# A change to a kernel

A Trainium2 kernel in raw Bass. Each change is traced through the code before it is run; then its result is given, and at the end why.

## The inputs

From the reference program:

~~~python
kernel_name = 'mk_metaformer_d1_conv_nchw256_r2_008c9d'
~~~

The reference program's inputs, by name, type and shape:

~~~text
x: float32 [4, 128, 32, 32]
L0_conv_qkv_cmp_w: float32 [128, 384]
L0_conv_qkv_cmp_b: float32 [384]
L0_conv_qkv_slc_w: float32 [128, 384]
L0_conv_qkv_slc_b: float32 [384]
L0_conv_cmpk_w1: float32 [2048, 256]
L0_conv_cmpk_b1: float32 [256]
L0_conv_cmpk_w2: float32 [256, 128]
L0_conv_cmpk_b2: float32 [128]
L0_conv_cmpv_w1: float32 [2048, 256]
L0_conv_cmpv_b1: float32 [256]
L0_conv_cmpv_w2: float32 [256, 128]
L0_conv_cmpv_b2: float32 [128]
L0_conv_pos_embed: float32 [1, 16, 128]
L0_conv_win_qkv_w: float32 [128, 384]
L0_conv_win_qkv_b: float32 [384]
L0_conv_win_proj_w: float32 [128, 128]
L0_conv_win_proj_b: float32 [128]
L0_conv_win_bias_table: float32 [169, 4]
L0_conv_proj_cmp_w: float32 [128, 128]
L0_conv_proj_cmp_b: float32 [128]
L0_conv_proj_slc_w: float32 [128, 128]
L0_conv_proj_slc_b: float32 [128]
L0_conv_gate_w1: float32 [128, 32]
L0_conv_gate_b1: float32 [32]
L0_conv_gate_w2: float32 [32, 3]
L0_conv_gate_b2: float32 [3]
L0_ffn_Wr: float32 [128, 8]
L0_ffn_br: float32 [8]
L0_ffn_ln_g: float32 [8, 128]
L0_ffn_ln_b: float32 [8, 128]
L0_ffn_W1: float32 [8, 128, 512]
L0_ffn_b1: float32 [8, 512]
L0_ffn_W2: float32 [8, 512, 128]
L0_ffn_b2: float32 [8, 128]
~~~

## The kernel

This version passes the check below. Parts that the changes do not touch are left out, as marked.

~~~python
import concourse.bass as bass
from concourse import mybir
import itertools
import math
from contextlib import ExitStack
F32 = mybir.dt.float32
U32 = mybir.dt.uint32
ALU = mybir.AluOpType
ACT = mybir.ActivationFunctionType
AX = mybir.AxisListType
B, C, H, W = 4, 128, 32, 32
N = H * W
NT = N // 128
HT = NT // 2
HEADS, HD = 4, 32
# ... lines 16 to 19 left out
NB = NBH * NBH
# ... lines 21 to 27 left out
NQ = 4
QTOK = N // NQ
# ... lines 30 to 35 left out
E, HF = 8, 512
# ... lines 37 to 42 left out
PSLOT = 6
O_LAG = 6
PW_LAG, OW_LAG = 2, 3
W_EARLY = 2
SEL_SP = 8
# ... lines 48 to 102 stand in the diff
        plan[name] = (bank, uses[bank])
        uses[bank] += 1
    def around(banks):
        turn = itertools.cycle(banks)
        def fill(*names):
            for name in names:
                put(next(turn), name)
        return fill
    def scores(s, t, b):
        for k in range(2):
            put(2 * (t % 2) + k, f"S{s}{t}{'ab'[k]}@{b}")
    def turned(s, t, b):
        for k in range(2):
            put(4 + k, f"T{s}{t}{'ab'[k]}@{b}")
# ... lines 117 to 121 left out
    for b in range(B):
# ... lines 123 to 147 left out
        for t in range(NT + F_LAG):
# ... lines 149 to 152 left out
            if t == 0 and h < B:
                put(6, f"mv@{h}")
            if t == T_LAG - 1:
                put(7, f"vt@{b}")
            if t == O_LAG:
                put(7, f"zs0@{b}")
            if t == O_LAG + 1:
                put(7, f"Os0@{b}")
            if t == NT and h < B:
                put(0, f"gh@{h}")
            if t == NT + 1 and h < B:
                put(1, f"zs1@{b}")
                put(7, f"k2@{h}")
            if t == NT + 2 and h < B:
                put(2, f"qc0@{h}")
                put(3, f"qc1@{h}")
                put(6, f"pj0@{b}")
            if t == NT + 1 and h == B:
# ... lines 171 to 178 stand in the diff
            put(5, f"pj1@{b}")
            put(4, f"Os1@{b}")
            scores("c", 0, h)
    b = B - 1
    late(f"pj1@{b}", f"Os1@{b}", *expert_names(STEP_OS))
    for k in range(STEP_OS + 1, NSTEP):
        if k == STEP_TT:
            late(f"tt0@{b}", f"tt1@{b}")
        if k == STEP_RT:
            late(f"rt@{b}")
        if k == STEP_RK:
            late(f"rk@{b}")
# ... lines 191 to 199 stand in the diff
    return ([f"fh{k}"] if 0 <= k - H_LAG < NALL else []) + [f"fx{k}"]
def compressed_extras(b, t):
    h, prev = b + 1, b - 1
# ... lines 203 to 224 left out
def build(nc, x, wqkv_c, wqkv_s, wqkv_w, w1k, w1v, w2k, w2v, gate_w1, gate_w2, projs, wr, fw1, fw2, fb1,
          fgb, fb2, bias_tab, cols_d, rows_d, ident_d, bias_d, before_d, pad_d, xs_d, z_d, t_d, out):
    plan, fills = psum_plan()
    with ExitStack() as ctx:
        def sb(name, shape, dt=F32):
            return ctx.enter_context(nc.sbuf_tensor(name, shape, dt))
# ... lines 231 to 246 left out
        before = sb("before", [128, 128])
        ones = sb("ones", [128, 128])
        wbias = sb("wbias", [128, 2, 2, 2 * WTOK])
        cols = sb("cols", [128, NCOL])
        rows = sb("rows", [128, NROW])
# ... lines 252 to 255 left out
        def col(name, p0=0, p1=128):
            return cols[p0:p1, COL[name]:COL[name] + 1]
# ... lines 258 to 275 left out
        hk = sb("hk", [128, 2, NB])
# ... lines 277 to 292 left out
        PT = R[:, 0:2 * HEADS * PSLOT * 128].rearrange("p (a h n) -> p a h n", a=2, h=HEADS)
# ... lines 294 to 309 left out
        g_cmp, g_win = wx_room[:, 0:N], wx_room[:, N:2 * N]
# ... lines 311 to 321 left out
        def xrow(n):
            return ring_slot(n, ROW, XRING, xrow_room, XROOM, qwT)
        def yrow(n):
            return ring_slot(n, C, XRING, xhatT[:, :, :].rearrange("p r c -> p (r c)"), YROOM,
                             xblk[:, :, :].rearrange("p k s -> p (k s)"))
# ... lines 327 to 342 stand in the diff
        xo = [x_tok[k][:, :, :].rearrange("p t c -> p (t c)") for k in range(2)]
        stats = sb("stats", [128, NT, 6])
        mv = sb("mv", [128, NT, 2])
# ... lines 346 to 375 left out
        cum = sb("cum", [128, NT + 1, E])
# ... lines 377 to 394 left out
        max_ready, prob_ready = sem("max_ready"), sem("prob_ready")
# ... lines 396 to 405 left out
        pay_ready, pay2_ready, scattered = sem("pay_ready"), sem("pay2_ready"), sem("scattered")
        dve_done = sem("dve_done")
        table_step, tail_ready, table_in = sem("table_step"), sem("tail_ready"), sem("table_in")
        tab_columns = sem("tab_columns")
        pad_in, t_in = sem("pad_in"), sem("t_in")
        xrow_in = [sem(f"xrow_in{i}") for i in range(XRING)]
        wx_ready = sem("wx_ready")
        y_out = [sem(f"y_out{i}") for i in range(XRING)]
# ... lines 414 to 439 left out
        def last_of_batch(b):
            return b in (SPLIT - 1, B - 1)
# ... lines 442 to 446 left out
        def _(sp):
            sp.dma_start(x_sb[:, :], x[0, :, :]).then_inc(x_in, 16)
            sp.dma_start(ident[:, :], ident_d).then_inc(const_in, 16)
            sp.dma_start(cols[:, :], cols_d).then_inc(const_in, 16)
            sp.dma_start(rows[:, :], rows_d[0, :].partition_broadcast(128)).then_inc(const_in, 16)
# ... lines 452 to 462 left out
            sp.dma_start(qkvs_sb[:, :], wqkv_s).then_inc(tail_in, 16)
            sp.dma_start(proj_sb[:, :, :], projs.rearrange("a p n -> p a n")).then_inc(tail_in, 16)
# ... lines 465 to 473 stand in the diff
                if b + 2 < B:
                    sp.wait_ge(*filled(f"xt1@{b + 1}"))
# ... lines 476 to 479 left out
                for i in range(SEL_SP):
                    idx = sp.value_load(topc[0:1, i:i + 1], min_val=0, max_val=NBLK - 1)
                    sp.dma_start(xg[:, i, :], xblk[:, bass.ds(idx, 1), :].rearrange("p a s -> p (a s)")).then_inc(xg_in, 16)
# ... lines 483 to 491 left out
                    sp.wait_ge(*filled(f"xt1@{b + 1}"))
                    sp.dma_start(b2_all, fb2[0, :].partition_broadcast(128)).then_inc(table_in, 16)
# ... lines 494 to 508 stand in the diff
                if n >= XRING:
                    sp.wait_ge(*row_stored(n - XRING))
# ... lines 511 to 518 stand in the diff
                for q in range(2):
                    for j in range(2):
                        sp.dma_start(zz[b % 2][j][:, 512 * q:512 * q + 512],
# ... lines 522 to 529 stand in the diff
                if n == NTILE[0]:
# ... lines 531 to 546 stand in the diff
        @block.gpsimd
        def _(pool):
# ... lines 549 to 563 left out
            def second_inverse_root(k, b):
                inverse_root(k)
                pool.wait_ge(rstd_ready, k + 1)
                gp.tensor_tensor(var2[:, 0, :], rstd[:, :], mv[:, :, 1], ALU.mult).then_inc(rstd2_step, 1)
                pool.wait_ge(rstd2_step, 5 * b + 1)
                gp.tensor_tensor(var2[:, 1, :], var2[:, 0, :], rstd[:, :], ALU.mult).then_inc(rstd2_step, 1)
                pool.wait_ge(rstd2_step, 5 * b + 2)
                gp.tensor_scalar(var2[:, 0, :], var2[:, 1, :], EPS_T, None, ALU.add).then_inc(rstd2_step, 1)
# ... lines 572 to 574 left out
                gp.tensor_tensor(var2[:, 1, :], rstd2[:, :], rstd[:, :], ALU.mult).then_inc(rstd2_step, 1)
# ... lines 576 to 599 left out
            def windows(b):
                for g in range(NGRP + 1):
                    if g < NGRP:
# ... lines 603 to 605 left out
                        gp.tensor_tensor(v, v, nmw[0:np_, g % 3, 0:n].unsqueeze(2).to_broadcast([np_, n, WTOK]),
                                         ALU.add).then_inc(wsub_ready, 1)
                    if g >= 1:
# ... lines 609 to 612 left out
                        gp.tensor_tensor(v, v, rZw[0:np_, k, 0:n].unsqueeze(2).to_broadcast([np_, n, WTOK]),
                                         ALU.mult).then_inc(wprob_ready, 1)
                    if g in (3, 4):
# ... lines 616 to 618 left out
                        for i in range(SEL_SP + n * (g - 3), SEL_SP + n * (g - 2)):
                            idx = pool.value_load(topc[0:1, i:i + 1], min_val=0, max_val=NBLK - 1)
                            last = gp.tensor_copy(xg[:, i, :], xblk[:, bass.ds(idx, 1), :].rearrange("p a s -> p (a s)"))
                        last.then_inc(xg_ready, 1)
            def scatter_row(b, k, t):
# ... lines 624 to 628 left out
                gp.indirect_dma_start(xs_d, bass.IndirectOffsetOnAxis(pos[:, NT * k + t:NT * k + t + 1], 0),
                                      pay[:, k, t, :], None).then_inc(scattered, 16)
# ... lines 631 to 637 stand in the diff
                return ROWS_EARLY if b == B - 2 else 0
            def expert_step(k):
                n = k - Y_LAG
                if not 0 <= n < NALL:
# ... lines 642 to 644 left out
                gp.indirect_dma_start(z_d, bass.IndirectOffsetOnAxis(xrow(n)[:, C + 1:C + 2].bitcast(U32), 0),
                                      yrow(n), None).then_inc(y_out[n % XRING], 16)
# ... lines 647 to 686 left out
        def _(act):
            sc = nc.scalar
            def copy_out(name, dst, src=None, bias=None, scale=1.0):
                act.wait_ge(*filled(name))
                src = bank(name) if src is None else src
# ... lines 692 to 708 left out
            def window_queries(b, i):
                dst, n = wparts(qwT, i)
# ... lines 711 to 720 left out
            def window_keys(h, i):
                name = f"kw{i}@{h}"
                act.wait_ge(*filled(name))
                for k, (mask, bias) in enumerate((("even", "bk_we"), ("odd", "bk_wo"))):
                    dst, n = wparts(kbdw[:, k, :], i)
# ... lines 726 to 744 left out
            def gate_hidden(h):
                name = f"gh@{h}"
                act.wait_ge(*filled(name))
                sc.activation(gh[:, 0:QTOK], bank(name)[:, 0:QTOK], ACT.Gelu, bias=col("gate_b1")).then_inc(read_sem(name), 1)
# ... lines 749 to 751 left out
            def exps(b, s, t, m):
                act.wait_ge(max_ready, b * 2 * NT + (NT if s == "s" else 0) + t + 1)
# ... lines 754 to 760 left out
            def second_chunk(b, s, t, m1):
                name = f"T{s}{t}b@{b}"
                act.wait_ge(*filled(name))
                dst = PT[0:m1, 1, :, 128 * (t % PSLOT):128 * (t % PSLOT) + 128]
                src = bank(name)[0:m1, :].rearrange("p (h n) -> p h n", h=HEADS)
                if s == "c":
                    sc.activation(dst, src, ACT.Copy, accum_out=impacc[0:m1, 1, t:t + 1]).then_inc(read_sem(name), 1)
                else:
                    sc.activation(dst, src, ACT.Copy).then_inc(read_sem(name), 1)
# ... lines 770 to 870 left out
            def selected_tiles(b):
                h = b + 1
                for t in range(NT + F_LAG):
# ... lines 874 to 892 left out
                    if t == STEP_AT - 1 and h == B:
                        act.wait_ge(ffn_in, 16 * (HC + 3))
                        act.wait_ge(*copied("tb0"))
# ... lines 896 to 929 left out
            def last_seam_and_experts(b):
                for k in range(STEP_OS, NSTEP):
                    if k == STEP_TT:
# ... lines 933 to 944 stand in the diff
            act.wait_ge(const_in, 48)
            opening()
# ... lines 947 to 951 left out
        @block.vector
        def _(dve):
# ... lines 954 to 959 stand in the diff
            ve.tensor_scalar(bq_scaled[:, :], cols[:, COL["bq_c"]:COL["bq_c"] + 2], SCALE, None, ALU.mult).then_inc(bq_ready, 1)
            ve.tensor_copy(dest[:, :], cols[:, COL_DEST:COL_DEST + 2 * NT]).then_inc(dest_ready, 1)
# ... lines 962 to 966 left out
            def row_sums(src, tiles=range(NT), started=None):
                for t in tiles:
                    last = ve.bn_stats(stats[:, t, :], src[:, t, :])
# ... lines 970 to 972 left out
            def row_variances(eps):
# ... lines 974 to 977 left out
                ve.tensor_scalar(vpe[:, :], mv[:, :, 1], eps, None, ALU.add).then_inc(var_ready, 1)
# ... lines 979 to 985 left out
            def window_keys(h, i):
                name = f"kw{i}@{h}"
                dve.wait_ge(*filled(name))
                for k, mask in enumerate(("even", "odd")):
                    dst, n = wparts(kbdw[:, k, :], i)
                    last = ve.tensor_scalar(dst, bank(name)[:, 0:n], col("bk_w"), col(mask), ALU.add, ALU.mult)
                last.then_inc(read_sem(name), 1)
            def compressed_values_and_gates(h):
                name = f"gv@{h}"
                dve.wait_ge(*filled(name))
                for j in range(NT // NQ):
                    at_ = 2 * C + 3 * NQ * j
# ... lines 998 to 1000 left out
                ve.tensor_tensor(v_sb[0:M1, 1, :], bank(name)[0:M1, C:2 * C], rows[0:M1, ROW_B2V:ROW_B2V + C],
                                 ALU.add).then_inc(read_sem(name), 1)
# ... lines 1003 to 1015 left out
            def branch_output(b, s, i):
                name, scale = f"O{s}{i}@{b}", f"{'gc' if s == 'c' else 'zs'}{i}@{b}"
                dst, by = (ocT, g_cmp) if s == "c" else (osT, z_slc)
# ... lines 1019 to 1022 left out
            def maxima(b, s, t, m):
# ... lines 1024 to 1026 left out
                ve.tensor_reduce(nmx[:, t % NRING, :].rearrange("p (a h) -> p a h", a=2),
                                 v.rearrange("p a (h m) -> p a h m", h=2), AX.X, ALU.max, negate=True)\
                  .then_inc(max_ready, 1)
# ... lines 1030 to 1037 left out
            def first_chunk(b, s, t):
                name = f"T{s}{t}a@{b}"
                dve.wait_ge(*filled(name))
                dst = PT[:, 0, :, 128 * (t % PSLOT):128 * (t % PSLOT) + 128]
                src = bank(name).rearrange("p (h n) -> p h n", h=HEADS)
# ... lines 1043 to 1045 left out
                else:
                    ve.tensor_copy(dst, src).then_inc(read_sem(name), 1)
            def window_scores(b, g):
# ... lines 1049 to 1052 left out
                ve.scalar_tensor_tensor(
# ... lines 1054 to 1056 left out
                    op0=ALU.mult, op1=ALU.add).then_inc(read_sem(f"SW{g}@{b}"), 1)
                dve.wait_ge(*copied(f"SW{g}@{b}"))
                ve.tensor_reduce(nmw[0:np_, k, 0:n], tw[k][0:np_, 0:m].rearrange("p (a m) -> p a m", m=WTOK),
                                 AX.X, ALU.max, negate=True).then_inc(wmax_ready, 1)
# ... lines 1061 to 1068 left out
            def window_outputs(b, q):
                name = f"OW{q}@{b}"
                dve.wait_ge(*filled(name))
                for w in range(4 * q, min(4 * q + 4, NWIN)):
                    r0, nr, c0, ncol = window(w)
# ... lines 1074 to 1080 left out
            def top_blocks(b):
# ... lines 1082 to 1094 left out
                ve.tensor_scalar(topc[0:1, :], topi[0:1, :], float(NBLK - 1), None, ALU.min).then_inc(sel_ready, 1)
# ... lines 1096 to 1109 left out
                link(ve.tensor_scalar(khalf[:, :, :], kflip[:, :, 0, :], col("m0"), None, ALU.mult))
            def selected_keys(b):
                flip(b, 0, "bk_s")
                for h in range(HEADS):
                    p0, p1 = HD * h, HD * h + HD
# ... lines 1115 to 1119 left out
            def selected_values(b):
                flip(b, 1, "bv_s")
                ve.scalar_tensor_tensor(
                    out=vselT[:, :].rearrange("p (k i) -> p k i", i=NPOS), in0=kflip[:, :, 1, :],
                    scalar=col("m1"), in1=khalf[:, :, :], op0=ALU.mult, op1=ALU.add).then_inc(vselT_ready, 1)
# ... lines 1125 to 1143 left out
            def router_maxima(b):
# ... lines 1145 to 1149 left out
                ve.tensor_tensor(ldif[:, 0, :], lmax[:, :, 1], lmax[:, :, 0], ALU.subtract).then_inc(ldif_ready, 1)
            def router_choices(b):
# ... lines 1152 to 1156 left out
                for i in range(2):
                    last = ve.tensor_tensor(oneh[:, i, :, :],
                                            rows[:, ROW_IOTA:ROW_IOTA + E].unsqueeze(1).to_broadcast([128, NT, E]),
                                            lidxf[:, :, i:i + 1].to_broadcast([128, NT, E]), ALU.is_equal)
                link(last)
                ve.tensor_tensor(picks[:, :, :], oneh[:, 0, :, :], oneh[:, 1, :, :], ALU.add).then_inc(picks_ready, 1)
            def router_weights(b):
                dve.wait_ge(lexp_ready, b + 1)
                link(ve.tensor_scalar(ldif[:, 2, :], ldif[:, 1, :], 1.0, None, ALU.add))
                link(ve.reciprocal(wtop[:, 0, :], ldif[:, 2, :]))
                link(ve.tensor_tensor(wtop[:, 1, :], wtop[:, 0, :], ldif[:, 1, :], ALU.mult))
                ve.tensor_copy(pay[:, :, :, C], wtop[:, :, :])
                dve.wait_ge(dest_ready, b + 1)
                ve.tensor_copy(pay[:, :, :, C + 1].bitcast(U32), dest[:, :].rearrange("p (k t) -> p k t", k=2))
# ... lines 1171 to 1186 stand in the diff
            def rows_of_picks(b):
                dve.wait_ge(*copied(f"rk@{b}"))
                for i in range(2):
                    last = ve.tensor_tensor(oneh[:, i, :, :], oneh[:, i, :, :], rkb[:, :, :], ALU.mult)
                link(last)
                link(ve.tensor_reduce(posf[:, :, :], oneh[:, :, :, :], AX.X, ALU.add))
                ve.tensor_copy(pos[:, :], posf[:, :, :].rearrange("p k t -> p (k t)")).then_inc(pay_ready, 1)
            def payload(b):
                dve.wait_ge(rstd2_step, 5 * b + 5)
                if b > 0:
                    dve.wait_ge(scattered, 16 * 2 * NT * b)
                for t in range(NT):
                    last = ve.tensor_scalar(pay[:, 0, t, 0:C], t_tok[:, t, :], mv[:, t, 0:1], var2[:, 1, t:t + 1],
                                            ALU.subtract, ALU.mult)
# ... lines 1201 to 1203 left out
            def opening():
# ... lines 1205 to 1209 left out
                for i in range(2):
                    name = f"vc{i}@0"
                    dve.wait_ge(*filled(name))
                    ve.tensor_scalar(vcT[:, 16 * i:16 * i + 16, :].rearrange("p r c -> p (r c)"), bank(name),
                                     col("bv_c"), None, ALU.add).then_inc(read_sem(name), 1)
# ... lines 1215 to 1266 left out
            def window_stage(b):
# ... lines 1268 to 1270 left out
                ve.tensor_reduce(impcol[0:M1, 1:2], impacc[0:M1, 1, :], AX.X, ALU.add).then_inc(impcol_ready, 1)
# ... lines 1272 to 1288 left out
            def selected_tiles(b):
                for t in range(NT + F_LAG):
# ... lines 1291 to 1297 left out
                        branch_output(b, "s", 0)
                    if t == NT:
                        selected_scales(b, 1)
# ... lines 1301 to 1313 stand in the diff
            def seam(b):
                branch_output(b, "s", 1)
                image_half(b, 1)
            def step(ins):
# ... lines 1318 to 1345 stand in the diff
                ve.tensor_copy(tab_i[:, :, at_:at_ + m],
                               bank(f"tb{q}")[0:1, 0:256].rearrange("p (k j) -> p k j", k=2)[:, :, 0:m])\
                  .then_inc(read_sem(f"tb{q}"), 1)
                dve.wait_ge(*copied(f"tb{q}"))
            def expert_step(k):
                name, n = f"fx{k}", k - Y_LAG
                dve.wait_ge(*filled(name))
                if 0 <= n < NALL:
                    if n == 0:
                        dve.wait_ge(table_in, 16)
                    last = ve.tensor_tensor(yb[:, n % 2, :], bank(name)[:, 0:C], b2_all[:, bass.ds(expert_of[n] * C, C)], ALU.add)
                if k < NALL:
# ... lines 1358 to 1360 left out
                    last = ve.tensor_scalar(xe[:, k % 4, :], bank(name)[:, C:2 * C], wx(k)[:, O_G:O_G + 1],
                                            wx(k)[:, O_LB:O_LB + 1], ALU.mult, ALU.add)
                last.then_inc(read_sem(name), 1)
                if 0 <= n + 1 < NALL:
                    expert_of[n + 1] = dve.value_load(tab_i[0:1, 0, n + 1:n + 2], min_val=0, max_val=E - 1)
                if 0 <= n < NALL:
                    if n >= XRING:
                        dve.wait_ge(*row_stored(n - XRING))
# ... lines 1369 to 1371 left out
            def half_sum(b, j, part):
                k, q = b % 2, slice(512 * j, 512 * j + 512)
                total = zz[k][0]
                if part == 0:
                    dve.wait_ge(zz_in[k][j], 32 * (b // 2) + 32)
                    ve.tensor_tensor(total[:, q], total[:, q], zz[k][1][:, q], ALU.add).then_inc(sum_half, 1)
                else:
# ... lines 1379 to 1381 left out
                    ve.tensor_tensor(total[:, q], total[:, q], t_all[b][:, q], ALU.add).then_inc(sum_ready, 1)
            def last_seam_and_experts(b):
                branch_output(b, "s", 1)
                expert_step(STEP_OS)
                image_half(b, 1)
                row_variances(EPS_T)
                for k in range(STEP_OS + 1, STEP_TT - 2):
                    expert_step(k)
                payload(b)
                for k in range(STEP_TT - 2, NSTEP):
                    if k == STEP_RT:
                        router_logits(b)
                        router_maxima(b)
                    if k == STEP_RT + 1:
                        router_choices(b)
                    if k == STEP_RK:
                        router_weights(b)
# ... lines 1399 to 1417 stand in the diff
            expert_of = {}
            done = [1]
            opening()
# ... lines 1421 to 1429 left out
        def _(pe):
# ... lines 1431 to 1516 left out
            def compressed_values_and_gates(h):
# ... lines 1518 to 1521 left out
                for j in range(NT // NQ):
                    at_ = 2 * C + 3 * NQ * j
# ... lines 1524 to 1532 left out
            def scores(b, s, t, m):
                q = qT if s == "c" else qTs
                for k in range(2):
                    name = f"S{s}{t}{'ab'[k]}@{b}"
                    claim(name)
                    p0 = 64 * k
                    mm(bank(name)[:, 0:2 * m], q[p0:p0 + 64, 128 * t:128 * t + 128],
                       kbd[p0:p0 + 64, :, 0:m], start=True, stop=True).then_inc(full_sem(name), 1)
# ... lines 1541 to 1566 left out
            def window_scores(b, g):
# ... lines 1568 to 1571 left out
                for i, p in enumerate(pairs_of(g)):
                    for j, w in enumerate(windows_of(p)):
                        for k in range(2):
                            p0 = 64 * k
# ... lines 1576 to 1788 left out
            def selected_tiles(b):
                h = b + 1
                for t in range(NT + F_LAG):
# ... lines 1792 to 1812 left out
                    if t == NT + 2 and h < B:
                        block_projection(h, "qc", 0)
# ... lines 1815 to 1821 stand in the diff
            def seam(b):
                two_branches_by_tokens(b, 1)
# ... lines 1824 to 1826 left out
            def table_rows(q):
                m = NTILE[q]
                pe.wait_ge(tab_columns, q + 1)
                claim(f"tb{q}")
                for k in range(2):
                    last = mm(bank(f"tb{q}")[0:1, 128 * k:128 * k + m], tab[0:m, k:k + 1], ident[0:m, 0:m],
                              start=True, stop=True)
                last.then_inc(full_sem(f"tb{q}"), 1)
            def expert_step(k):
                n = k - H_LAG
                if 0 <= n < NALL:
# ... lines 1838 to 1847 left out
                if 0 <= n < NALL:
                    if n == 0:
                        pe.wait_ge(*copied("tb0"))
# ... lines 1851 to 1857 left out
                if 0 <= n < NALL:
                    pe.wait_ge(*copied(f"fh{n + H_LAG}"))
                    for c in range(HC):
                        last = mm(bank(name)[:, 0:C], hT(n)[:, 128 * c:128 * c + 128],
                                  fw_sb[:, bass.ds(e, 1), W1X + C * c:W1X + C * c + C].rearrange("p a n -> p (a n)"),
# ... lines 1863 to 1868 left out
            def last_seam_and_experts(b):
                two_branches_by_tokens(b, 1)
                branch_output(b, "s", 1, (128, 128))
                expert_step(STEP_OS)
                third_branch_by_tokens(b, 1)
                for k in range(STEP_OS + 1, NSTEP):
                    if k == STEP_TT:
                        router_input(b)
                    if k == STEP_RT:
                        router_logits(b)
                    if k == STEP_RK:
                        ranks(b)
# ... lines 1881 to 1889 stand in the diff
            for b in range(B):
                compressed_tiles(b)
# ... lines 1892 to 1897 left out
def kernel(**inputs):
    import numpy as np
    import concourse.bacc as bacc
    from concourse.bass_utils import run_bass_kernel_spmd
    p = {k.replace("L0_conv_", "").replace("L0_ffn_", "f_"): np.asarray(v) for k, v in inputs.items()}
    cols = np.zeros((128, NCOL), np.float32)
    def put(name, v):
        v = v.reshape(-1)
        cols[:v.size, COL[name]] = v
# ... lines 1907 to 1910 left out
    for s, k in (("c", "cmp"), ("s", "slc"), ("w", "win")):
        bias = p[f"qkv_{k}_b" if s != "w" else "win_qkv_b"]
        put(f"bq_{s}", bias[0:C])
        if s != "s":
            put(f"bk_{s}", bias[C:2 * C])
        if s == "c":
            put("bv_c", bias[2 * C:])
        if s == "s":
            put("bk_s", bias[C:2 * C].reshape(NPOS, L).T)
            put("bv_s", bias[2 * C:].reshape(NPOS, L).T)
    for a in range(2):
        put(f"b1k{a}", p["cmpk_b1"][C * a:C * a + C])
        put(f"b1v{a}", p["cmpv_b1"][C * a:C * a + C])
    even = (np.arange(128) // HD) % 2 == 0
    for name, at in (("even", even), ("odd", ~even)):
        cols[at, COL[name]] = 1.0
        cols[at, COL["bk_w" + name[0]]] = p["win_qkv_b"][C:2 * C][at]
        cols[at, COL["b2k" + name[0]]] = p["cmpk_b2"][at]
    put("gate_b1", np.tile(p["gate_b1"], NQ))
    half = (np.arange(128) // NPOS) % 2
    cols[:, COL["m0"]] = half == 0
# ... lines 1932 to 1938 stand in the diff
    cols[:, COL_DEST:COL_DEST + 2 * NT] = (np.arange(128)[:, None, None] * NT + np.arange(NT) + np.array([0, B * N])[:, None]).reshape(128, -1)
# ... lines 1940 to 1947 stand in the diff
    biases = np.zeros((HT, 3, HT, C), np.float32)
    for t in range(HT):
        biases[t, :, t, :] = np.stack([p["proj_cmp_b"], p["proj_slc_b"], p["win_proj_b"]])
    pad = np.zeros((NPADROWS, ROW), np.float32)
    pad[:, C + 1] = (2 * B * N + np.arange(NPADROWS, dtype=np.int32)).view(np.float32)
    flipped = p["win_bias_table"].reshape(SIDE, SIDE, HEADS)[::-1, ::-1].transpose(2, 0, 1)
    arrays = {
        "x": p["x"].reshape(B, C, N),
# ... lines 1956 to 1958 left out
        "projs": np.stack([p["proj_cmp_w"], p["proj_slc_w"], p["win_proj_w"]]),
        "wr": p["f_Wr"], "fw1": p["f_W1"], "fw2": p["f_W2"], "fb2": p["f_b2"].reshape(1, E * C),
        "fb1": p["f_b1"].reshape(E, HC, 128).transpose(2, 0, 1),
        "fgb": np.stack([p["f_ln_g"].T, p["f_ln_b"].T], axis=2), "pad_d": pad,
        "before_d": np.triu(np.ones((128, 128), np.float32), 1),
        "bias_tab": np.stack([flipped[:, WS - 1 - r:SIDE - r, WS - 1 - c:SIDE - c].reshape(-1)
# ... lines 1965 to 1977 left out
~~~

## The check

Each version is built for the chip and then run in the instruction-level simulator with its race detector on. The run must end, and the outputs must be finite and agree with the reference within bounds. A version can fail by a data race, a semaphore race, a deadlock, NaN or inf, wrong values, a read of memory that it has not written, or a refusal by the build. The simulator fills memory that was never written with NaN and refuses most reads of bytes that still belong to an earlier tile. The race detector takes semaphore waits and drains, with what follows from them, as order. Queue order serves between TensorE's matmuls and transposes, except in the row-tile case below; on another engine it does not order a compute instruction's write after an earlier compute instruction's read, whatever the distance. It also counts as data races, when nothing orders them, two engines on one PSUM bank and 32-partition quadrant, reads included; two matmuls from different row tiles of one tiling mode into one bank and quadrant; and two Pool instructions in which different Q7 cores both read or both write the same 16 partitions, the cores being counted from each operand's start partition. A wait on an engine's compute instruction covers its earlier compute instructions. Most reads of SBUF or PSUM bytes last written under another tensor's name are refused, padding included.

## Change 1, to the kernel above

~~~diff
--- before.py
+++ after.py
@@ -48,55 +48,53 @@
 SEL_STEP = NGRP - 2
 WPARTS = [(0, 10), (10, 10), (20, 5)]
 ROW = C + 2
-SPLIT = 2
-BATCH = [list(range(SPLIT)), list(range(SPLIT, B))]
-CAP = [len(g) * N + 128 for g in BATCH]
-NTILE = [2 * len(g) * N // 128 + E - 1 for g in BATCH]
+SPLIT = 3
+EARLY, LATE = (0, 1), (2, 3)
+CAP = B * N + 128
+NFULL = 2 * SPLIT * N // 128 - (E - 1)
+NDONE = 2 * SPLIT * N // 128 + E - 1
+NTILE = [NFULL, 2 * B * N // 128 + E - 1 - NFULL]
 NPAD = E
-REGION = [E * c + NPAD * 128 for c in CAP]
-ORIGIN = [0, REGION[0]]
+REGION = [E * CAP + NPAD * 128]
 NALL = sum(NTILE)
-NPADROWS = 2 * (E + NPAD) * 128
+NPADROWS = (E + NPAD) * 128
 ZROWS = 2 * B * N + NPADROWS
 O_B1, O_G, O_LB = HF, HF + HC, HF + HC + 1
 W1X = HF + HC + 2
 WPK = W1X + HC * C
-TSTEP = 24
+TSTEP = B * N // 128
 Y_LAG, H_LAG = 5, 3
 W_AHEAD = 2
 XRING, WRING = 16, 6
 XROOM, WROOM, YROOM, HROOM = 8, 4, 8, 2
 NSTEP = NALL + Y_LAG
 SCATTER_OF = 100
-PAD_AT = 31
+PAD_AT = 32
 ROWS_EARLY = 0
 STEP_AT = 7
 STEP_OS = NT + F_LAG - STEP_AT
-STEP_TT, STEP_RT, STEP_RK, STEP_TAB = STEP_OS + 6, STEP_OS + 7, STEP_OS + 10, STEP_OS + 16
-TAB_SLOT = 0 if SPLIT == B - 1 else 2
-TAB_BANK = 6 if SPLIT == B - 1 else 7
-def sums_load(b):
-    return NTILE[0] + XRING + (-1, 2, 7)[b]
+STEP_TT, STEP_RT, STEP_RK, STEP_TAB = STEP_OS + 6, STEP_OS + 7, STEP_OS + 10, STEP_OS + 17
+TAB_AT = 3
 def out_step(b):
-    return NTILE[0] + (9, 13, 18)[b]
+    return NDONE + (10, 13)[b]
 def sum_part(k, b):
     j = k - out_step(b)
     return ((j // 2, j % 2),) if 0 <= j < 4 else ()
 def out_half(k, b):
     j = k - out_step(b) - 3
     return (j // 2,) if j in (0, 2) else ()
-def batch_of(n):
-    return 0 if n < NTILE[0] else 1
 COLS = ["bq_c", "bq_s", "bk_c", "bv_c", "bk_s", "bv_s", "bq_w", "bk_w", "even", "odd", "bk_we", "bk_wo", "b2ke", "b2ko", "b1k0", "b1k1", "b1v0", "b1v1",
-        "gate_b1", "m0", "m1", "j", "j128", "j128b", "quads", "bv_w"]
+        "gate_b1", "m0", "m1", "j", "j128", "quads", "bv_w"]
 COL = {n: i for i, n in enumerate(COLS)}
 COL_POS = len(COLS)
 COL_DEST = COL_POS + NPOS
 NCOL = COL_DEST + 2 * NT + 16
 ROW_B2V, ROW_IOTA, ROW_BASE, ROW_STEP = 0, 128, 136, 144
 ROW_GB, ROW_BR = ROW_STEP + TSTEP, ROW_STEP + TSTEP + 3
-ROW_BASE1 = ROW_BR + E
-NROW = ROW_BASE1 + E
+ROW_FULL = ROW_BR + E
+ROW_NEXT = ROW_FULL + TSTEP
+ROW_JUMP = ROW_NEXT + 2 * E
+NROW = ROW_JUMP + 2 * E
 def psum_plan():
     plan, uses = {}, [0] * 8
     def put(bank, name):
@@ -171,8 +169,8 @@
                 late(f"zs1@{b}")
             if t == NT + 2 and h == B:
                 late(f"pj0@{b}")
-            if t == TAB_SLOT + 6 and b == SPLIT:
-                put(TAB_BANK, "tb0")
+            if t == TAB_AT and b == SPLIT:
+                put(6, "tb0")
             if t >= STEP_AT and h == B:
                 late(*expert_names(t - STEP_AT))
         if h < B:
@@ -191,9 +189,9 @@
         if k == STEP_TAB:
             late("tb1")
         late(*expert_names(k))
-        for i in BATCH[0]:
+        for i in EARLY:
             late(*(f"out{j}@{i}" for j in out_half(k, i)))
-    for i in BATCH[1]:
+    for i in LATE:
         late(f"out0@{i}", f"out1@{i}")
     return plan, uses
 def expert_names(k):
@@ -327,16 +325,19 @@
         def hT(n):
             return ring_slot(n, HF, 4, r_vc, HROOM, qT)
         b2_all = x_sb[:, :]
-        steps = sb("steps", [128, E, TSTEP])
+        hk_flat = hk[:, :, :].rearrange("p a m -> p (a m)")
+        steps = hk_flat[:, 0:E * TSTEP].rearrange("p (e s) -> p e s", e=E)
+        past = hk_flat[:, E * TSTEP:E * TSTEP + 6 * E].rearrange("p (k s) -> p k s", k=3)
         cnt = sb("cnt", [128, 2, E])
-        ntl = sb("ntl", [128, E])
-        upto = sb("upto", [128, E])
-        past = sb("past", [max(NTILE), 2, E])
+        run = [sb(f"run{k}", [128, 3 * E]) for k in range(3)]
+        taken = sb("taken", [128, E + 1])
+        marks = sb("marks", [128, 3 * E + 2])
+        jump = sb("jump", [128, 2 * E])
         tab = sb("tab", [max(NTILE), 2])
         tabf = sb("tabf", [max(NTILE), 2])
         tab_i = sb("tab_i", [1, 2, NALL], U32)
         tailf = sb("tailf", [1, E])
-        tail_i = sb("tail_i", [1, 2, E], U32)
+        tail_i = sb("tail_i", [1, E], U32)
         t_all = [R[:, N * k:N * k + N] for k in range(B - 1)] + [t_tok[:, :, :].rearrange("p t c -> p (t c)")]
         zz = [(r_vw[:, 0:N], r_vw[:, N:2 * N]),
               tuple(kbdw[:, k, 0:N] for k in range(2))]
@@ -465,9 +466,7 @@
             sp.dma_start(bias_sb[:, :], bias_d).then_inc(tail_in, 16)
             sp.dma_start(wr_sb[:, :], wr).then_inc(tail_in, 16)
             sp.dma_start(before[:, :], before_d).then_inc(tail_in, 16)
-            for q in range(2):
-                r0, p0 = ORIGIN[q] + E * CAP[q], ((E + NPAD) * q + E) * 128
-                sp.dma_start(xs_d[r0:r0 + NPAD * 128, :], pad_d[p0:p0 + NPAD * 128, :]).then_inc(pad_in, 16)
+            sp.dma_start(xs_d[E * CAP:E * CAP + NPAD * 128, :], pad_d[E * 128:(E + NPAD) * 128, :]).then_inc(pad_in, 16)
             sp.wait_ge(*filled("xt1@0"))
             sp.dma_start(x_sb[:, :], x[1, :, :]).then_inc(x_in, 16)
             for b in range(B):
@@ -494,15 +493,15 @@
                 if b + 1 < B:
                     sp.wait_ge(t_ready, b + 1)
                     sp.dma_start(t_d[b, :, :], t_tok[:, :, :].rearrange("p t c -> p (t c)")).then_inc(t_stored, 16)
-            def tail_pad(q, e):
+            def tail_pad(e):
                 if e == 0:
-                    sp.wait_ge(tail_ready, q + 1)
-                row = sp.value_load(tail_i[0:1, q, e:e + 1], min_val=0, max_val=sum(REGION) - 128)
-                p0 = ((E + NPAD) * q + e) * 128
-                sp.dma_start(xs_d[bass.ds(row, 128), :], pad_d[p0:p0 + 128, :]).then_inc(pad_in, 16)
+                    sp.wait_ge(tail_ready, 1)
+                row = sp.value_load(tail_i[0:1, e:e + 1], min_val=0, max_val=sum(REGION) - 128)
+                sp.dma_start(xs_d[bass.ds(row, 128), :], pad_d[128 * e:128 * e + 128, :]).then_inc(pad_in, 16)
             def rows_written(q):
-                sp.wait_ge(pad_in, 16 * (2 + E * (q + 1)))
-                sp.wait_ge(scattered, 16 * 2 * NT * (BATCH[q][-1] + 1))
+                if q:
+                    sp.wait_ge(pad_in, 16 * (1 + E))
+                sp.wait_ge(scattered, 16 * 2 * NT * (B if q else SPLIT))
                 sp.wait_ge(*copied(f"tb{q}"))
             def load_rows(n):
                 k = n % XRING
@@ -511,8 +510,8 @@
                 row = sp.value_load(tab_i[0:1, 1, n:n + 1], min_val=0, max_val=sum(REGION) - 128)
                 sp.dma_start(xrow(n), xs_d[bass.ds(row, 128), :]).then_inc(xrow_in[k], 16)
             def load_sums(b):
-                q = 0 if b < SPLIT else 1
-                for n in range(NTILE[0] + q * NTILE[1] - XRING, NTILE[0] + q * NTILE[1]):
+                done = NDONE if b < SPLIT else NALL
+                for n in range(done - XRING, done):
                     sp.wait_ge(*row_stored(n))
                 if b >= 2:
                     sp.wait_ge(*filled(f"out1@{b - 2}"))
@@ -522,8 +521,6 @@
                                      z_d[(j * B + b) * N:(j * B + b + 1) * N, :]
                                      .rearrange("(p t) c -> p (t c)", p=128)[:, 512 * q:512 * q + 512])\
                           .then_inc(zz_in[b % 2][q], 16)
-            for e in range(E):
-                tail_pad(0, e)
             rows_written(0)
             sp.wait_ge(*filled(f"SW{NGRP - 1}@{B - 1}"))
             for n in range(NALL):
@@ -531,16 +528,13 @@
                     rows_written(1)
                 load_rows(n)
                 if 0 <= n - PAD_AT < E:
-                    tail_pad(1, n - PAD_AT)
+                    tail_pad(n - PAD_AT)
                 if n == STEP_OS + XRING:
                     sp.wait_ge(*filled(f"Os1@{B - 1}"))
                     sp.wait_ge(t_stored, 16 * (B - 1))
                     for b in range(B - 1):
                         sp.dma_start(t_all[b], t_d[b, :, :]).then_inc(t_in, 16)
-                for b in BATCH[0]:
-                    if n == sums_load(b):
-                        load_sums(b)
-            for b in BATCH[1]:
+            for b in range(B):
                 load_sums(b)
             for k in range(2):
                 sp.wait_ge(out_done[k], 32 * (B // 2))
@@ -631,7 +625,8 @@
             def scatter_rows(b):
                 sent = rows_ahead(b)
                 for i in range((2 * NT - sent) // 2):
-                    pool.wait_ge(max_ready, (b + 1) * 2 * NT + NT + i + 1)
+                    if b + 1 < SPLIT:
+                        pool.wait_ge(max_ready, (b + 1) * 2 * NT + NT + i + 1)
                     for j in (sent + 2 * i, sent + 2 * i + 1):
                         scatter_row(b, j // NT, j % NT)
             def rows_ahead(b):
@@ -933,12 +928,12 @@
                         for i in range(2):
                             router_input(b, i)
                     expert_step(k)
-                    for i in BATCH[0]:
+                    for i in EARLY:
                         for j in out_half(k - 1, i):
                             result(i, j)
                         for j in out_half(k - 2, i):
                             store(i, j)
-                for i in BATCH[1]:
+                for i in LATE:
                     for j in range(2):
                         result(i, j)
                         store(i, j)
@@ -954,6 +949,9 @@
             ve = nc.vector
             for k in range(8):
                 ve.memset(ps[:, 512 * k:512 * k + 512], 0.0).then_inc(bank_read[k], 1)
+            for k in range(3):
+                ve.memset(run[k][:, :], 0.0)
+            ve.memset(marks[:, :], 0.0)
             ve.memset(cum[:, :, :], 0.0).then_inc(table_step, 1)
             dve.wait_ge(table_step, 1)
             dve.wait_ge(const_in, 48)
@@ -1171,16 +1169,14 @@
                 ve.tensor_scalar(dest[:, :], dest[:, :], float(N), None, ALU.add).then_inc(dest_ready, 1)
             def ranks(b):
                 name = f"rk@{b}"
-                base = ROW_BASE if b < SPLIT else ROW_BASE1
                 dve.wait_ge(*filled(name))
                 last = ve.tensor_tensor(rkb[:, :, :], bank(name)[:, 0:NT * E].rearrange("p (t e) -> p t e", e=E),
-                                        rows[:, base:base + E].unsqueeze(1).to_broadcast([128, NT, E]), ALU.add)
+                                        rows[:, ROW_BASE:ROW_BASE + E].unsqueeze(1).to_broadcast([128, NT, E]), ALU.add)
                 if last_of_batch(b):
                     last = ve.tensor_copy(cnt[:, int(b >= SPLIT), :], bank(name)[:, NT * E:NT * E + E])
                 last.then_inc(read_sem(name), 1)
             def counts(b):
-                if last_of_batch(b):
-                    ve.memset(cum[:, :, :], 0.0)
+                if b == B - 1:
                     return
                 link(ve.tensor_reduce(picked[:, :], picks[:, :, :].rearrange("p t e -> p e t"), AX.X, ALU.add))
                 link(ve.tensor_tensor(cum[:, :, :], cum[:, :, :], picked[:, :].unsqueeze(1).to_broadcast([128, NT + 1, E]), ALU.add))
@@ -1301,13 +1297,16 @@
                     if t == NT + 2:
                         image_half(b, 0)
                     if b == SPLIT:
-                        if t == TAB_SLOT:
-                            tails_and_tiles(0)
-                        if t == TAB_SLOT + 2:
-                            tiles_up_to(0)
-                        if t == TAB_SLOT + 4:
-                            table_columns(0)
-                        if t == TAB_SLOT + 7:
+                        if t == 0:
+                            full_tiles()
+                        if t == 1:
+                            running_sums(3)
+                            first_list()
+                        if t == 2:
+                            taken_tiles()
+                        if t == 3:
+                            tiles_with_rows(0)
+                        if t == TAB_AT + 1:
                             table_rows(0)
                     if t >= STEP_AT and b + 1 == B:
                         expert_step(t - STEP_AT)
@@ -1318,28 +1317,56 @@
                 done[0] += 1
                 ins.then_inc(table_step, 1)
                 dve.wait_ge(table_step, done[0])
-            def tails_and_tiles(q):
-                base = ROW_BASE1 if q else ROW_BASE
-                step(ve.tensor_tensor(tailf[:, :], cnt[0:1, q, :], rows[0:1, base:base + E], ALU.add))
-                ve.tensor_copy(tail_i[:, q, :], tailf[:, :]).then_inc(tail_ready, 1)
+            ends = marks[:, E:3 * E + 2].rearrange("p (q e) -> p q e", q=2)[:, :, 0:E]
+            def tails():
+                step(ve.tensor_tensor(tailf[:, :], cnt[0:1, 1, :], rows[0:1, ROW_BASE:ROW_BASE + E], ALU.add))
+                ve.tensor_copy(tail_i[:, :], tailf[:, :]).then_inc(tail_ready, 1)
+            def over(q, at_):
                 step(ve.tensor_tensor(steps[:, :, :], cnt[:, q, :].unsqueeze(2).to_broadcast([128, E, TSTEP]),
-                                      rows[:, ROW_STEP:ROW_STEP + TSTEP].unsqueeze(1).to_broadcast([128, E, TSTEP]), ALU.is_gt))
-                step(ve.tensor_reduce(ntl[:, :], steps[:, :, :], AX.X, ALU.add))
-                step(ve.tensor_copy(upto[:, 0:1], ntl[:, 0:1]))
-            def tiles_up_to(q):
-                for e in range(1, E):
-                    step(ve.tensor_tensor(upto[:, e:e + 1], upto[:, e - 1:e], ntl[:, e:e + 1], ALU.add))
-            def table_columns(q):
+                                      rows[:, at_:at_ + TSTEP].unsqueeze(1).to_broadcast([128, E, TSTEP]), ALU.is_gt))
+            def full_tiles():
+                over(0, ROW_FULL)
+                step(ve.tensor_reduce(run[0][:, E:2 * E], steps[:, :, :], AX.X, ALU.add))
+            def tiles_with_rows(q):
+                over(q, ROW_STEP)
+                step(ve.tensor_reduce(ends[:, q, :], steps[:, :, :], AX.X, ALU.add))
+            def running_sums(stages):
+                n = 2 ** stages
+                for i, (k0, k1) in enumerate(((0, 1), (1, 2), (2, 1), (1, 2))[0:stages]):
+                    src, dst = run[k0], run[k1]
+                    step(ve.tensor_tensor(dst[:, E:E + n], src[:, E:E + n], src[:, E - 2 ** i:E - 2 ** i + n], ALU.add))
+            def list_columns(q, first_row):
                 m = NTILE[q]
-                first = col("j128b", 0, m) if q else col("j128", 0, m)
-                step(ve.tensor_scalar(past[0:m, 0, :], upto[0:m, :], col("j", 0, m), None, ALU.is_le))
-                step(ve.tensor_scalar(past[0:m, 1, :], ntl[0:m, :], -128.0, float(CAP[q]), ALU.mult, ALU.add))
-                step(ve.tensor_tensor(past[0:m, 1, :], past[0:m, 1, :], past[0:m, 0, :], ALU.mult))
-                step(ve.tensor_reduce(tabf[0:m, :], past[0:m, :, :], AX.X, ALU.add))
                 if q:
                     dve.wait_ge(*filled("tb0"))
                 ve.tensor_scalar(tab[0:m, 0:1], tabf[0:m, 0:1], float(E - 1), None, ALU.min)
-                ve.tensor_tensor(tab[0:m, 1:2], tabf[0:m, 1:2], first, ALU.add).then_inc(tab_columns, 1)
+                ve.tensor_tensor(tab[0:m, 1:2], first_row, col("j128", 0, m), ALU.add).then_inc(tab_columns, 1)
+            def first_list():
+                m = NTILE[0]
+                step(ve.tensor_scalar(past[0:m, 0, 0:E], run[1][0:m, E:2 * E], col("j", 0, m), None, ALU.is_le))
+                step(ve.tensor_scalar(past[0:m, 1, 0:E], run[0][0:m, E:2 * E], -128.0, float(CAP), ALU.mult, ALU.add))
+                step(ve.tensor_tensor(past[0:m, 1, 0:E], past[0:m, 1, 0:E], past[0:m, 0, 0:E], ALU.mult))
+                step(ve.tensor_reduce(tabf[0:m, :], past[0:m, 0:2, 0:E], AX.X, ALU.add))
+                list_columns(0, tabf[0:m, 1:2])
+            def taken_tiles():
+                step(ve.tensor_scalar(taken[:, :], run[1][:, E - 1:2 * E], float(NFULL), None, ALU.min))
+                step(ve.tensor_tensor(marks[:, 0:E], taken[:, 1:E + 1], taken[:, 0:E], ALU.subtract))
+            def second_list_parts():
+                step(ve.tensor_tensor(run[0][:, E:3 * E].rearrange("p (q e) -> p q e", q=2), ends,
+                                      marks[:, 0:2 * E].rearrange("p (q e) -> p q e", q=2), ALU.subtract))
+                step(ve.tensor_tensor(jump[:, :].rearrange("p (q e) -> p q e", q=2),
+                                      marks[:, 1:2 * E + 1].rearrange("p (q e) -> p q e", q=2), ends, ALU.subtract))
+                step(ve.scalar_tensor_tensor(out=jump[:, :], in0=jump[:, :], scalar=128.0,
+                                             in1=rows[:, ROW_JUMP:ROW_JUMP + 2 * E], op0=ALU.mult, op1=ALU.add))
+            def second_list():
+                m = NTILE[1]
+                step(ve.tensor_scalar(past[0:m, 0, :], run[2][0:m, E:3 * E], col("j", 0, m), None, ALU.is_le))
+                ve.tensor_tensor(past[0:m, 1, :], past[0:m, 0, :], rows[0:m, ROW_NEXT:ROW_NEXT + 2 * E], ALU.mult)
+                step(ve.tensor_tensor(past[0:m, 2, :], past[0:m, 0, :], jump[0:m, :], ALU.mult))
+                step(ve.tensor_reduce(tabf[0:m, :], past[0:m, 1:3, :], AX.X, ALU.add))
+                step(ve.scalar_tensor_tensor(out=tabf[0:m, 1:2], in0=marks[0:m, 0:1], scalar=128.0,
+                                             in1=tabf[0:m, 1:2], op0=ALU.mult, op1=ALU.add))
+                list_columns(1, tabf[0:m, 1:2])
             def table_rows(q):
                 m, at_ = NTILE[q], NTILE[0] * q
                 dve.wait_ge(*filled(f"tb{q}"))
@@ -1399,19 +1426,23 @@
                         ranks(b)
                         rows_of_picks(b)
                         counts(b)
+                    if k == STEP_RK + 2:
+                        tails()
                     if k == STEP_RK + 3:
-                        tails_and_tiles(1)
+                        tiles_with_rows(1)
                     if k == STEP_RK + 4:
-                        tiles_up_to(1)
+                        second_list_parts()
                     if k == STEP_RK + 5:
-                        table_columns(1)
+                        running_sums(4)
+                    if k == STEP_RK + 6:
+                        second_list()
                     if k == STEP_TAB + 1:
                         table_rows(1)
                     expert_step(k)
-                    for i in BATCH[0]:
+                    for i in EARLY:
                         for j, part in sum_part(k, i):
                             half_sum(i, j, part)
-                for i in BATCH[1]:
+                for i in LATE:
                     for j in range(2):
                         for part in range(2):
                             half_sum(i, j, part)
@@ -1815,7 +1846,7 @@
                     if t == NT + 2:
                         two_branches_by_tokens(b, 0)
                         third_branch_by_tokens(b, 0)
-                    if t == TAB_SLOT + 6 and b == SPLIT:
+                    if t == TAB_AT and b == SPLIT:
                         table_rows(0)
                     if t >= STEP_AT and h == B:
                         expert_step(t - STEP_AT)
@@ -1881,9 +1912,9 @@
                     if k == STEP_TAB:
                         table_rows(1)
                     expert_step(k)
-                    for i in BATCH[0]:
+                    for i in EARLY:
                         result(i, out_half(k, i))
-                for i in BATCH[1]:
+                for i in LATE:
                     result(i, range(2))
             pe.wait_ge(const_in, 48)
             opening()
@@ -1932,7 +1963,6 @@
     cols[:, COL["m1"]] = half == 1
     cols[:, COL["j"]] = np.arange(128)
     cols[:, COL["j128"]] = 128 * np.arange(128)
-    cols[:, COL["j128b"]] = ORIGIN[1] + 128 * (np.arange(128))
     cols[:, COL_POS:COL_POS + NPOS] = p["pos_embed"].reshape(C, NPOS)
     cols[::32, COL["quads"]] = 1.0
     put("bv_w", p["win_qkv_b"][2 * C:])
@@ -1940,8 +1970,11 @@
     rows = np.zeros((1, NROW), np.float32)
     rows[0, ROW_B2V:ROW_B2V + C] = p["cmpv_b2"]
     rows[0, ROW_IOTA:ROW_IOTA + E] = np.arange(E)
-    rows[0, ROW_BASE:ROW_BASE + E] = ORIGIN[0] + CAP[0] * np.arange(E)
-    rows[0, ROW_BASE1:ROW_BASE1 + E] = ORIGIN[1] + CAP[1] * np.arange(E)
+    rows[0, ROW_BASE:ROW_BASE + E] = CAP * np.arange(E)
+    rows[0, ROW_FULL:ROW_FULL + TSTEP] = 128 * np.arange(1, TSTEP + 1) - 1
+    rows[0, ROW_NEXT:ROW_NEXT + 2 * E] = 1
+    rows[0, ROW_NEXT + E - 1] = 1 - E
+    rows[0, ROW_JUMP:ROW_JUMP + 2 * E] = CAP * rows[0, ROW_NEXT:ROW_NEXT + 2 * E]
     rows[0, ROW_STEP:ROW_STEP + TSTEP] = 128 * np.arange(TSTEP)
     rows[0, ROW_GB:ROW_GB + 3] = p["gate_b2"]
     rows[0, ROW_BR:ROW_BR + E] = p["f_br"]
~~~

### Trace

1. Hunks in order.
- Constants: SPLIT=3, NFULL=48-7=41, NDONE=55, NTILE=[41,30], NALL=71, NSTEP=76, CAP=4224, REGION=34816, TSTEP=32, NPADROWS=2048, PAD_AT=32.
- Rows and columns: `j128b` and `ROW_BASE1` go; `ROW_FULL`, `ROW_NEXT` and `ROW_JUMP` come.
- PSUM plan: `tb0` is put in bank 6 at t=3 of batch 3; `out` names go by EARLY/LATE.
- SBUF: `steps` and `past` become views of `hk`; `run`, `taken`, `marks`, `jump` are new; `tail_i` shrinks.
- SP: one pad DMA at first, one set of tail pads, new `pad_in` and `scattered` counts, all `load_sums` after the loop.
- Pool: `max_ready` pacing only for b+1<3.
- ACT and PE: loop sets and the `tb0` slot.
- Vector: memsets, one base, `cum` never reset, new list arithmetic and slots.
- Host: table contents.

2. Counts. `last_of_batch` holds for b=2 and 3. `cnt[:, int(b >= SPLIT), :]` gives slot 0 at b=2 and slot 1 at b=3. `counts` returns only at b=3, so `cum` runs on over all batches. Slot 0 is the total of three batches, slot 1 of four. One expert has at most 4096 rows, and CAP=4096+128 leaves one tail tile. `ROW_BASE` is 4224e for every batch, so ranks stay unique.

3. Does the first list hold only finished rows? `ROW_FULL` is 128s-1 for s=1..32, and `is_gt` counts floor(cnt/128). The 6144 rows make 48 tiles; eight remainders, each under a tile, lose at most 7 whole tiles, so at least 41 are full. List entries j=0..40 all lie inside.

4. Prefix sums, three stages. Columns 0..7 of each `run` are zero from the opening memset, followed by `dve.wait_ge(table_step, 1)` on the later `cum` memset; a wait covers earlier Vector instructions. Stages: run0 to run1 shift 1, run1 to run2 shift 2, run2 to run1 shift 4. The result is in run1[8:16] and run0 keeps the counts. `first_list` reads exactly run1 and run0. The row is Σ(4224-128·full)+128j, which is expert base plus 128·(j-prefix). Correct.

5. Marks. `taken` is nine prefixes from run1[7], a zero, clipped at 41. `marks[0:8]` is tiles taken per expert. `ends` views marks[8:26] as 2×9 and keeps 8 of each: marks[8:16] and marks[17:25]. marks[16] remains the memset zero. Nothing unwritten is read.

6. Second list. run0[8:24] becomes ends0-taken, then ends1-marks[8:16]=ends1-ends0. `jump` for q=0 takes marks[1:9]: the next expert's taken count, and for e=7 marks[8]=ends0[0]. `ROW_NEXT[7]=-7` returns to expert 0. For q=1 it takes marks[9:17], whose last is marks[16]=0, so the final jump leads to 8·CAP. Each jump is next start minus old end. Four stages end in run2, with shifts 1,2,4,8; shift 8 reads from column 0, in bounds. `second_list` compares run2. The first row offset, 128·marks[0], is added at the end. Every operand starts at partition 0, and scalars are immediates or [m,1] columns.

7. Bounds. Σends1 lies from 64 to 71, so at most 7 of 30 entries are pads. The largest row is 33792+6·128=34560, below the limit 34688. Eight pad tiles are written at 33792. Expert reaches 8 there and `ALU.min` with 7 clips it. Tail rows reach at most 7·4224+4096=33664. Each partial last tile is covered by 128 pad rows from its tail, written without touching scattered rows (all below cnt1).

8. Read-after-write on Vector: the Trainium skill's Vector engine page warns that the DRAIN does not make same-engine reads safe. Each result is followed by `step`, which waits. The one unwaited write is `past[0:m,1,:]`; the next `step` is a later Vector instruction whose wait covers it before the reduce. `list_columns` reads `tabf` after a `step`. Closed.

9. The `hk` views. E·TSTEP+6E=304 floats are needed out of 2·NB. NBH's definition is left out; the view must fit for the build. The two views do not overlap: 0..255 and 256..303. `steps` is first written at t=0 of `selected_tiles(3)`, `past` at t=1. The hidden layer for batch 3 feeds `k2@3`, planned in batch 2's loop, and batch 3's scores on PE come after it; Vector has waited on those for its maxima. No batch 4 writes `hk`. Same tensor name, so no foreign bytes. Another use of `hk` in the expert phase would be in omitted lines; none is printed.

10. `tb0` timing. Vector t=1 raises `tab_columns` to 1; PE at t=3 waits for 1; Vector reads the bank at t=4. ACT waits `copied("tb0")` at t=6. No cycle. Bank 6 in this batch: `mv@h` and `pj0@b` on bank 6 need h<B, so `tb0` stands alone among the printed puts there, in both plan and PE order. Columns 0..40 and 128..168 fit the bank.

11. `tb1`. With S=STEP_OS: `ranks` at S+10, tails S+12, ends S+13, parts S+14, sums S+15, list S+16; PE transposes at S+17=STEP_TAB, Vector reads at S+18. `tab_i` columns 41..70 are filled. SP needs them at n=41. The tail wait stands after load 32, which needs row 16 stored, at about step 21; steps up to 31 have their rows already, so `tails` is reachable if S+12 is at most 32. S=1+F_LAG and F_LAG's value is left out, but it would need to be near 20 to break this.

12. SP counts. `pad_in`: one plus eight DMAs, waited as 16·9 at n=41; pads are issued after n=32..39. `scattered`≥768 for three batches: could batch 3's scatters fill it? `payload(3)` itself waits 16·16·3=768, so no. Batch 2's scatters lose their `max_ready` pacing; `payload` writes `pay` and its reuse is gated by `scattered`, so the pace guards no printed buffer.

13. Is concurrent DRAM traffic disjoint? First-list loads are below floor(cnt0/128) tiles per expert; batch 3 scatters start at cnt0; pads at cnt1. Disjoint. The second list loads after `rows_written(1)`, with 1024 scatter counts.

14. Sums. Tiles holding the first three batches end at Σends0≤55, since q=0 segments come first. `load_sums(0..2)` waits rows 39..54; batch 3 waits 55..70. Ring order covers older ones. Load 70 already needs row 54, stored near step 59. Vector halves of b=0 run at k=65..68, of b=1 at 68..71; at k=68 b=0 goes first. PE outputs fall at 68,70 and 71,73; ACT's last store is at k=75, the last step. `load_sums(2)` waits `out1@0` (k=70), `load_sums(3)` `out1@1` (k=73); neither is needed inside the loop.

15. Space. Out: steps 768 bytes, ntl, upto, past 128, tail_i 32, tab_i 56, cols 4. In: run 288, taken 36, marks 104, jump 64, rows +256 (187 to 251 floats). The total falls.

16. Weighing. No printed line fails. The riskiest new accesses are the `hk` views, closed by PE order through batch 3's scores, and the early full-tile loads, closed by the floor count and `scattered`≥768. Residual doubt lies in omitted users of `hk` and the removed names. The forecast is a pass.

Verdict before the run: it passes the check (chance of passing: 80 in 100).

### Result

The version passed the check. It also gave the right result on a Trainium2 chip.

## Why change 1 passed

A near version deadlocked:

~~~text
DeadlockException: Deadlock detected!
simulate(): machine quiescent with 5 timeline(s) still parked — deadlock:
  Core 0: ACT waits for an instruction of its own.
  Core 0: ACT is stuck at I-5879 (EventSemaphore, just before kernel.py:688): out_done1 (Sem127) is 16 and must be >= 32. ACT I-5882 (DMACopy, kernel.py:924) would add 16, but comes 2 instructions after this wait, on the same engine; 1 more instruction would add to it.
[cut]
~~~

From that version to this one:

~~~diff
--- before.py
+++ after.py
@@ -77,5 +77,5 @@
 TAB_AT = 3
 def out_step(b):
-    return NDONE + (10, 14)[b]
+    return NDONE + (10, 13)[b]
 def sum_part(k, b):
     j = k - out_step(b)
~~~

The tightest place is the end of the step loop. `NSTEP = NALL + Y_LAG` is 71+5=76, so the last k is 75. ACT issues `store(i, j)` for `out_half(k - 2, i)`, two steps after the half's PE step.

With `return NDONE + (10, 13)[b]`, `out_step(1)` is 55+13=68. `out_half` yields halves 0 and 1 at k=71 and 73, and ACT stores them at 73 and 75. The second store falls on the last step.

The near version has 14. Its halves come at 72 and 74, so the stores fall at 74 and 76, and k=76 never runs. PE's output and ACT's `result` (k=75) still happen, but the second store of batch 1 is never issued.

The message shows this: `out_done1` is 16 and must be >= 32. The next instruction that would add, DMACopy I-5882, stands behind the wait on ACT itself. Likely that wait guards batch 3's reuse of batch 1's output buffer; its line is left out.

The deciding rule comes from the code: every store of the `EARLY` batches must have its slot at or below k=75; those of `LATE` come after the loop. The message confirms that an engine stuck at a wait does not reach its own later increment.

The rest holds too: 48 tiles leave at least 41 full, and batch 3 scatters start past them.

The trace in hindsight. The forecast was right. Step 14 reached the deciding number: "ACT's last store is at k=75, the last step"; the near run shows that one step later hangs. Step 16 ranked other places as riskiest.

Step 8 is false in "The one unwaited write is `past[0:m,1,:]`": `list_columns` also writes `tab[0:m, 0:1]` with no increment, covered by the next instruction's `tab_columns`, and `tail_i` has no Vector wait.

The other numbers recount as given. Steps 9 and 11 rested on left-out values, NB and F_LAG, and step 12 on part of the scatter code. The pass settles for this build that the `hk` view fits and that the tail wait is reached.

To carry over. When a change moves work scheduled at fixed steps of a software-pipelined loop, add each engine's lag to the last item's step and compare it with the loop's last trip. An item past the end is silently skipped, and a later wait on its increment hangs.
